# A change to a kernel

A Trainium2 kernel in raw Bass for eight cores. Each change is traced through the code before it is run; then its result is given, and at the end why.

## The inputs

From the reference program:

~~~python
kernel_name = 'mk_conv_preact_d1_conv_nchw96_1f175a'
_drawn_inputs = setup_inputs
def setup_inputs(seed: int = 0):
    np.random.seed(seed)
    _w = jnp.asarray
    def _rec_inputs():
        import jax
        import jax.numpy as jnp
        _gk = jax.random.key(seed)
        x = -0.0002221 + 1 * jax.random.normal(jax.random.fold_in(_gk, 1), (4, 96, 256, 256), jnp.float32)
        return x
    x = _rec_inputs()
    def _L0_conv_setup():
        import jax, jax.numpy as jnp
        import numpy as np
        from jax import lax
        DIM = 96
        HID = int(DIM * 2.0)
        C2 = HID * 2
        P = 8
        B, H, W = (4, 256, 256)
        def _dwconv(x, w):
            return lax.conv_general_dilated(x, w, window_strides=(1, 1), padding='SAME', feature_group_count=x.shape[1], dimension_numbers=('NCHW', 'OIHW', 'NCHW'))
        key = jax.random.key(seed)
        ks = jax.random.split(key, 7)
        x = jax.random.normal(ks[0], (B, DIM, H, W), dtype=jnp.float32)
        w_in = jax.random.normal(ks[1], (C2, DIM), dtype=jnp.float32) * (1.0 / np.sqrt(DIM))
        w_dw = jax.random.normal(ks[2], (C2, 1, 3, 3), dtype=jnp.float32) * (1.0 / 3.0)
        w_dw3 = jax.random.normal(ks[3], (HID, 1, 3, 3), dtype=jnp.float32) * (1.0 / 3.0)
        w_dw5 = jax.random.normal(ks[4], (HID, 1, 5, 5), dtype=jnp.float32) * (1.0 / 5.0)
        fft_filt = jnp.ones((C2, 1, 1, P, P // 2 + 1), dtype=jnp.float32)
        w_out = jax.random.normal(ks[5], (DIM, HID), dtype=jnp.float32) * (1.0 / np.sqrt(HID))
        return {'x': x, 'w_in': w_in, 'w_dw': w_dw, 'w_dw3': w_dw3, 'w_dw5': w_dw5, 'fft_filt': fft_filt, 'w_out': w_out}
    _L0_conv_all = _L0_conv_setup()
    _L0_conv_in = {k: v for k, v in _L0_conv_all.items() if k in ('w_in', 'w_dw', 'w_dw3', 'w_dw5', 'fft_filt', 'w_out', )}
    del _L0_conv_all
    return {
        "x": x,
        "L0_conv_w_in": _L0_conv_in["w_in"],
        "L0_conv_w_dw": _L0_conv_in["w_dw"],
        "L0_conv_w_dw3": _L0_conv_in["w_dw3"],
        "L0_conv_w_dw5": _L0_conv_in["w_dw5"],
        "L0_conv_fft_filt": _L0_conv_in["fft_filt"],
        "L0_conv_w_out": _L0_conv_in["w_out"],
    }
def setup_inputs(seed=0):
    import zlib
    import numpy as np
    out = dict(_drawn_inputs(seed))
    spreads = {'L0_conv_fft_filt': (1.0, 0.2)}
    factors = {}
    for name, (base, spread) in spreads.items():
        noise = np.random.default_rng([zlib.crc32(name.encode()), seed]).standard_normal(out[name].shape)
        drawn = base * np.exp(spread * noise) if base else spread * noise
        out[name] = jnp.asarray(drawn.astype(out[name].dtype))
    for name, factor in factors.items():
        out[name] = (out[name] * factor).astype(out[name].dtype)
    return out
~~~

## The kernel

This version passes the check below.

~~~python
from contextlib import ExitStack
import concourse.bass as bass
from concourse import mybir
F32 = mybir.dt.float32
F32R = mybir.dt.float32r
ALU = mybir.AluOpType
AF = mybir.ActivationFunctionType
B, DIM, H, W = 4, 96, 256, 256
NCORES = 2 * B
HID = 2 * DIM
C2 = 2 * HID
CT = C2 // 128
HALF = H // 2
P8 = 8
F64 = P8 * P8
NR = HALF // P8 + 1
NM = W // P8
NPATCH = NR * NM
NT = HALF // P8
NJ = W // 16 + 1
OFF = 3
TILES = NT * NJ
ABOVE = ((2, 1), (2, 0))
BESIDE = ((0, 3), (0, 4), (2, 1), (2, 0))
KFEAT = 112
NROW, NSIDE, NTOP = 14 * P8, 4 * P8, 48
SIDE = P8 + NSIDE
WIDE = 68
PIECE = 4
PIECES = (NROW + NSIDE + NTOP) // PIECE
CHUNK = 96
COLUMNS = tuple(range(0, NM, 2)) + tuple(range(1, NM, 2))
OWN = NM * NT
KEPT = TILES - NT
GROW = 128 * KEPT + NTOP * NM
EPS = 1e-5
def wait(eng, sem, value):
    if value > 0:
        eng.wait_ge(sem, value)
def dram(tensor, offset, dims):
    return bass.AP(tensor.tensor, offset, dims)
def view(ap, start, dims):
    return bass.AP(ap.tensor, ap.offset + start, [list(ap.ap[0])] + dims)
def stage_spectra(nc, io, keep):
    STEP = 1024
    NSTEP = (H - NR * P8) * W // STEP
    GP = 16
    GROUPS = NPATCH // 2 // GP
    UNIT = 8
    UNITS = NPATCH // 2 // UNIT
    X_RING, P_RING = 5, 4
    PART = NR * P8 / H
    with ExitStack() as ctx:
        sb = lambda name, shape, dt=F32: ctx.enter_context(nc.sbuf_tensor(name, shape, dt))
        sem = lambda name: ctx.enter_context(nc.semaphore(name))
        ps = ctx.enter_context(nc.psum_tensor("psA", [128, 8, 512], F32))
        U_RING = 3
        MEAN, VAR, BIAS, FEAT, FILT = 6, 7, 6, 6, 7
        xhat, w_parts = keep["xhat"], keep["w_parts"]
        xs = sb("xs", [DIM, X_RING, STEP])
        xp = sb("xp", [128, P_RING, GP, DIM])
        stats_rest = sb("stats_rest", [DIM, NSTEP * STEP // 512, 6])
        stats_wave = sb("stats_wave", [DIM, UNITS, 6])
        squares = sb("squares", [DIM, 2 * UNIT, F64 - 1])
        power_act = sb("power_act", [DIM, UNITS // 2])
        stats_zero = sb("stats_zero", [DIM, 2, 6])
        mv = sb("mv", [DIM, 3, 2])
        small = sb("small", [DIM, 14])
        part = sb("part", [DIM, 1])
        mean, power, var, dev, vin, ve, sd, r, step, scale, shift, spread, gap, var_p = (small[:, k:k + 1] for k in range(14))
        power_odd = sb("power_odd", [DIM, 1])[:]
        w_in = sb("w_in", [DIM, C2])
        w_scaled = sb("w_scaled", [DIM, C2])
        group = sb("group", [DIM, DIM])
        mix = sb("mix", [40, F64])
        filt = sb("filt", [40, C2])
        sel3, sel5 = sb("sel3", [81, KFEAT]), sb("sel5", [75, 3, KFEAT])
        q3 = sb("q3", [81, 2, HID])
        q5 = sb("q5", [75, 2, 3, HID])
        dft = sb("dft", [128, 128])
        dft_in = sem("dft_in")
        params = sem("params")
        x_in = [sem(f"x_in{k}") for k in range(X_RING)]
        xp_in = [sem(f"xp_in{k}") for k in range(P_RING)]
        x_used, zero_used = sem("x_used"), sem("zero_used")
        waves_used = [sem("waves_used_dve"), sem("waves_used_act")]
        products = sem("products")
        feat_ps, feat_sb = sem("feat_ps"), sem("feat_sb")
        spectra, kept = sem("spectra"), sem("kept")
        channel, g_mean, g_in, g_var = sem("channel"), sem("g_mean"), sem("g_in"), sem("g_var")
        var_eps, root, shifts, bias_ps = sem("var_eps"), sem("root"), sem("shifts"), sem("bias_ps")
        vchain = sem("vchain")
        block = ctx.enter_context(nc.Block())
        PARAMS = 11
        @block.sync
        def _(sp):
            def load_patches(g):
                wait(sp, spectra, (g - P_RING + 1) * (GP // UNIT))
                sp.dma_start(xp[:, g % P_RING], io["x_patches"][:, g * GP:(g + 1) * GP]).then_inc(xp_in[g % P_RING], 16)
            sp.dma_start(dft[:], io["dft"]).then_inc(dft_in, 16)
            for g in range(P_RING - 1):
                load_patches(g)
            for dst, src in ((q3[:, 0], io["q3a"]), (q3[:, 1], io["q3b"]), (q5[:, 0], io["q5a"]), (q5[:, 1], io["q5b"]),
                             (sel3[:], io["sel3"]), (sel5[:], io["sel5"]), (mix[:], io["mix"]), (filt[:], io["filt"]),
                             (w_in[:], io["w_in"]), (group[:], io["group"]),
                             (xhat[DIM:DIM + 1].rearrange("p f n -> p (f n)"), io["bias_row"])):
                sp.dma_start(dst, src).then_inc(params, 16)
            for g in range(P_RING - 1, GROUPS):
                load_patches(g)
        @block.vector
        def _(v):
            def chain(ins):
                chain.n += 1
                ins.then_inc(vchain, 1)
                v.wait_ge(vchain, chain.n)
            chain.n = 0
            def rest(n):
                v.wait_ge(x_in[n % X_RING], 16 * (n // X_RING + 1))
                for j in range(STEP // 512):
                    ins = v.bn_stats(stats_rest[:, n * (STEP // 512) + j, :], xs[:, n % X_RING, j * 512:(j + 1) * 512])
                ins.then_inc(x_used, 1)
            def waves(u):
                v.wait_ge(kept, u + 1)
                for h in range(2):
                    ins = v.bn_stats(stats_wave[:, u + h, :],
                                     ps[0:DIM, 2 * (u % U_RING) + h].rearrange("p (n f) -> p n f", f=F64)[:, :, 1:])
                ins.then_inc(waves_used[0], 1)
            def zero_frequency(h):
                v.wait_ge(kept, (h + 1) * UNITS // 2)
                v.bn_stats(stats_zero[:, h, :], xhat[0:DIM, 0, h * NPATCH // 2:(h + 1) * NPATCH // 2]).then_inc(zero_used, 1)
            v.memset(part[:], PART)
            for n in range(GROUPS):
                for u in range(n * GP // UNIT, (n + 1) * GP // UNIT):
                    if u % 2 == 0:
                        waves(u)
                    if u < NSTEP:
                        rest(u)
                    if u == NSTEP:
                        v.wait_ge(x_used, NSTEP)
                        v.bn_aggr(mv[:, 0], stats_rest[:].rearrange("p a b -> p (a b)"))
                    if u == UNITS // 2 + 1:
                        zero_frequency(0)
                if n == 2:
                    v.wait_ge(params, 16 * PARAMS)
                    v.tensor_tensor(q3[:, 0], q3[:, 0], q3[:, 1], ALU.mult).then_inc(products, 1)
                    v.tensor_tensor(q5[:, 0], q5[:, 0], q5[:, 1], ALU.mult).then_inc(products, 1)
            zero_frequency(1)
            v.wait_ge(waves_used[0], UNITS // 2)
            v.wait_ge(waves_used[1], UNITS // 2)
            v.bn_aggr(mv[:, 1], stats_wave[:].rearrange("p a b -> p (a b)"))
            v.tensor_reduce(power_odd, power_act[:], mybir.AxisListType.X, ALU.add)
            v.wait_ge(zero_used, 2)
            chain(v.bn_aggr(mv[:, 2], stats_zero[:].rearrange("p a b -> p (a b)")))
            (mean_rest, var_rest), (mean_wave, var_wave), (mean_zero, var_zero) = ((mv[:, k, 0:1], mv[:, k, 1:2]) for k in range(3))
            v.scalar_tensor_tensor(gap, mean_zero, 1 / P8, mean_rest, ALU.mult, ALU.subtract)
            v.scalar_tensor_tensor(power, mean_wave, mean_wave, var_wave, ALU.mult, ALU.add)
            chain(v.scalar_tensor_tensor(var_p, power_odd, (F64 - 1) / 2 / (UNITS // 2 * 2 * UNIT * (F64 - 1)), var_zero, ALU.mult, ALU.add))
            v.scalar_tensor_tensor(mean, gap, PART, mean_rest, ALU.mult, ALU.add).then_inc(channel, 1)
            v.scalar_tensor_tensor(spread, gap, gap, part[:], ALU.mult, ALU.mult)
            chain(v.scalar_tensor_tensor(var_p, power, (F64 - 1) / 2, var_p, ALU.mult, ALU.add))
            chain(v.tensor_scalar(spread, spread, var_rest, 1 - PART, ALU.add, ALU.mult))
            chain(v.scalar_tensor_tensor(var, var_p, PART / F64, spread, ALU.mult, ALU.add))
            v.wait_ge(channel, 1)
            v.wait_ge(g_mean, 1)
            chain(v.tensor_tensor(dev, mean, ps[0:DIM, MEAN, 0:1], ALU.subtract))
            v.scalar_tensor_tensor(vin, dev, dev, var, ALU.mult, ALU.add).then_inc(g_in, 1)
            v.wait_ge(g_var, 1)
            v.tensor_scalar(ve, ps[0:DIM, VAR, 0:1], EPS, None, ALU.add).then_inc(var_eps, 1)
            v.wait_ge(root, 1)
            chain(v.reciprocal(r, sd))
            v.wait_ge(var_eps, 1)
            chain(v.scalar_tensor_tensor(step, r, r, ve, ALU.mult, ALU.mult))
            chain(v.tensor_scalar(step, step, -0.5, 1.5, ALU.mult, ALU.add))
            chain(v.tensor_tensor(scale, r, step, ALU.mult))
            v.scalar_tensor_tensor(shift, ps[0:DIM, MEAN, 0:1], -float(P8), scale, ALU.mult, ALU.mult).then_inc(shifts, 1)
            chain(v.tensor_scalar(w_scaled[:], w_in[:], scale, None, ALU.mult))
            chain(v.tensor_copy(w_parts[0][0:DIM], w_scaled[:]))
            v.tensor_tensor(w_parts[1][0:DIM], w_scaled[:], w_parts[0][0:DIM].bitcast(F32), ALU.subtract)
            v.wait_ge(bias_ps, 1)
            chain(v.tensor_copy(w_parts[0][DIM:DIM + 1], ps[0:1, BIAS, 0:C2]))
            v.tensor_tensor(w_parts[1][DIM:DIM + 1], ps[0:1, BIAS, 0:C2], w_parts[0][DIM:DIM + 1].bitcast(F32), ALU.subtract)
        @block.gpsimd
        def _(pool):
            for n in range(NSTEP):
                wait(pool, x_used, n - X_RING + 1)
                pool.dma_start(xs[:, n % X_RING], io["x_rest"][:, n * STEP:(n + 1) * STEP]).then_inc(x_in[n % X_RING], 16)
        @block.tensor
        def _(pe):
            pe.wait_ge(dft_in, 16)
            for u in range(UNITS):
                g, at = divmod(u * UNIT, GP)
                if at == 0:
                    pe.wait_ge(xp_in[g % P_RING], 16 * (g // P_RING + 1))
                wait(pe, kept, u - U_RING + 1)
                wait(pe, waves_used[(u - U_RING) % 2], (u - U_RING) // 2 + 1)
                for n in range(UNIT):
                    ins = pe.matmul(ps[0:DIM, 2 * (u % U_RING) + n // 4, n % 4 * 128:(n % 4 + 1) * 128], xp[:, g % P_RING, at + n], dft[:],
                                    start=True, stop=True)
                ins.then_inc(spectra, 1)
                if u == 10:
                    pe.wait_ge(products, 2)
                    pe.matmul(ps[0:KFEAT, FEAT, 0:HID], sel3[:], q3[:, 0], start=True, stop=True)
                    for k in range(3):
                        pe.matmul(ps[0:KFEAT, FEAT, HID:2 * HID], sel5[:, k], q5[:, 0, k], start=(k == 0), stop=(k == 2))
                    for ct in range(CT):
                        ins = pe.matmul(ps[:, FILT, ct * F64:(ct + 1) * F64], filt[:, ct * 128:(ct + 1) * 128], mix[:], start=True, stop=True)
                    ins.then_inc(feat_ps, 1)
            pe.wait_ge(feat_sb, 1)
            pe.wait_ge(channel, 1)
            pe.matmul(ps[0:DIM, MEAN, 0:1], group[:], mean, start=True, stop=True).then_inc(g_mean, 1)
            pe.wait_ge(g_in, 1)
            pe.matmul(ps[0:DIM, VAR, 0:1], group[:], vin, start=True, stop=True).then_inc(g_var, 1)
            pe.wait_ge(shifts, 1)
            pe.matmul(ps[0:1, BIAS, 0:C2], shift, w_in[:], start=True, stop=True).then_inc(bias_ps, 1)
        @block.scalar
        def _(act):
            for u in range(UNITS):
                act.wait_ge(spectra, u + 1)
                first = 2 * (u % U_RING)
                act.copy(xhat[0:DIM, :, 2 * UNIT * u:2 * UNIT * (u + 1)],
                         ps[0:DIM, first:first + 2].rearrange("p b (n f) -> p f (b n)", f=F64)).then_inc(kept, 1)
                if u % 2:
                    wait(act, waves_used[1], u // 2)
                    act.activation(squares[:], view(ps[0:DIM, first], 1, [[F64, 2 * UNIT], [1, F64 - 1]]), AF.Square,
                                   accum_out=power_act[:, u // 2:u // 2 + 1]).then_inc(waves_used[1], 1)
                if u == 14:
                    act.wait_ge(feat_ps, 1)
                    act.copy(keep["feat"][:, :, 0], ps[0:KFEAT, FEAT, 0:HID])
                    act.copy(keep["feat"][:, :, 1], ps[0:KFEAT, FEAT, HID:2 * HID])
                    act.copy(keep["filt"][:].rearrange("p c f -> p (c f)"), ps[:, FILT, 0:CT * F64]).then_inc(feat_sb, 1)
            act.wait_ge(var_eps, 1)
            act.activation(sd, ve, AF.Sqrt).then_inc(root, 1)
def stage_mix(nc, keep, scratch):
    FQ = 2
    STEPS = F64 // FQ
    HALVES = NPATCH // 2
    X_RING, Y_RING = 4, 6
    AHEAD = 2
    UNITS = 4
    PASSES = ((0, 0), (1, 0), (0, 1))
    with ExitStack() as ctx:
        sb = lambda name, shape, dt=F32: ctx.enter_context(nc.sbuf_tensor(name, shape, dt))
        sem = lambda name: ctx.enter_context(nc.semaphore(name))
        ps = ctx.enter_context(nc.psum_tensor("psB", [128, 8, 512], F32))
        xhat, w_parts = keep["xhat"], keep["w_parts"]
        xt = [sb(f"xt{k}", [DIM + 1, X_RING, FQ, NPATCH], F32R) for k in ("_high", "_low")]
        y = sb("y", [128, Y_RING, FQ, NPATCH])
        high_set, low_set, mixed = sem("high_set"), sem("low_set"), sem("mixed")
        copied = [sem("copied_dve"), sem("copied_act")]
        stored = [sem(f"y_stored{k}") for k in range(Y_RING)]
        block = ctx.enter_context(nc.Block())
        def copy_unit(eng, scaled, n):
            slot = n // FQ % Y_RING
            wait(eng, stored[slot], all_stored(slot, n // FQ // Y_RING))
            eng.wait_ge(mixed, n + 1)
            bank = 2 * (n % UNITS)
            filt = keep["filt"][:, n // FQ % CT, n // (CT * FQ) * FQ + n % FQ:][:, 0:1]
            scaled(y[:, slot, n % FQ].rearrange("p (h n) -> p h n", h=2), ps[:, bank:bank + 2, 0:HALVES], filt).then_inc(copied[n % 2], 1)
        runs = [[(max(ct * 128, s * HID), min((ct + 1) * 128, (s + 1) * HID), s) for s in range(2)] for ct in range(CT)]
        runs = [[run for run in group if run[0] < run[1]] for group in runs]
        def all_stored(slot, times):
            return 16 * times * len(runs[slot % CT])
        @block.sync
        def _(sp):
            for n in range(STEPS * CT):
                step, ct = divmod(n, CT)
                for k in range(2):
                    sp.wait_ge(copied[k], n + 1)
                for first, last, s in runs[ct]:
                    sp.dma_start(dram(scratch["y"], (((first - s * HID) * F64 + step * FQ) * 2 + s) * NPATCH,
                                      [[F64 * 2 * NPATCH, last - first], [2 * NPATCH, FQ], [1, NPATCH]]),
                                 y[first - ct * 128:last - ct * 128, n % Y_RING]).then_inc(stored[n % Y_RING], 16)
            for k in range(Y_RING):
                sp.wait_ge(stored[k], all_stored(k, STEPS * CT // Y_RING))
        @block.scalar
        def _(act):
            def high(h):
                wait(act, mixed, (h - X_RING + 1) * CT * FQ)
                act.copy(xt[0][:, h % X_RING], xhat[:, h * FQ:(h + 1) * FQ]).then_inc(high_set, 1)
            for h in range(AHEAD):
                high(h)
            for h in range(STEPS):
                for ct in range(CT):
                    copy_unit(act, lambda out, p, filt: act.activation(out, p, AF.Copy, scale=filt), (h * CT + ct) * FQ + 1)
                    if ct == 0 and h + AHEAD < STEPS:
                        high(h + AHEAD)
        @block.vector
        def _(v):
            def low(h):
                v.wait_ge(high_set, h + 1)
                v.tensor_tensor(xt[1][:, h % X_RING], xhat[:, h * FQ:(h + 1) * FQ], xt[0][:, h % X_RING].bitcast(F32), ALU.subtract).then_inc(low_set, 1)
            for h in range(AHEAD):
                low(h)
            for h in range(STEPS):
                for ct in range(CT):
                    copy_unit(v, lambda out, p, filt: v.tensor_scalar(out, p, filt, None, ALU.mult), (h * CT + ct) * FQ)
                    if ct == 1 and h + AHEAD < STEPS:
                        low(h + AHEAD)
        @block.tensor
        def _(pe):
            for n in range(STEPS * CT * FQ):
                h, ct, f = n // (CT * FQ), n // FQ % CT, n % FQ
                pe.wait_ge(low_set, h + 1)
                wait(pe, copied[n % 2], (n - UNITS) // 2 + 1)
                for i, (wk, xk) in enumerate(PASSES):
                    for half in range(2):
                        ins = pe.matmul(ps[:, 2 * (n % UNITS) + half, 0:HALVES], w_parts[wk][:, ct * 128:(ct + 1) * 128],
                                        xt[xk][:, h % X_RING, f, half * HALVES:(half + 1) * HALVES], start=(i == 0), stop=(i == 2))
                ins.then_inc(mixed, 1)
def stage_conv(nc, io, keep, scratch):
    PASSES = ((0, 0), (1, 0), (0, 1))
    D_RING, H_RING, L_RING = 3, 3, 2
    AHEAD = 2
    SMALL_RING = 3
    B_RING = 4
    MAKE_RING = 4
    O_RING = 3
    G_RING = 3
    TOPS = 16
    ROW, LEAD = 24, 8
    MAT = (4 * ROW + LEAD) * P8
    with ExitStack() as ctx:
        sb = lambda name, shape, dt=F32: ctx.enter_context(nc.sbuf_tensor(name, shape, dt))
        sem = lambda name: ctx.enter_context(nc.semaphore(name))
        ps = ctx.enter_context(nc.psum_tensor("psC", [128, 8, 512], F32))
        OUT, TOP = (0, O_RING), (6, 7)
        d = sb("d", [128, D_RING, 2, NPATCH])
        y_high = sb("y_high", [128, H_RING, 2, OWN], F32R)
        y_low = sb("y_low", [128, L_RING, 2, OWN], F32R)
        d_top = sb("d_top", [128, SMALL_RING, 2, NM])
        m_row = sb("m_row", [128, 2 * CHUNK, NROW])
        m_side = sb("m_side", [128, 2 * CHUNK, NSIDE])
        m_tops = sb("m_top", [128, 2 * CHUNK + 1, NTOP])
        m_top = m_tops[:, 0:2 * CHUNK]
        side_pad = sb("side_pad", [128, 2, P8 + 4 * (WIDE - P8)])
        mat = [sb(f"mat{k}", [128, 2, MAT], F32R) for k in ("_high", "_low")]
        shared = sb("shared", [128, B_RING * PIECE * 128])
        basis = shared[0:KFEAT].rearrange("p (n c f) -> p n c f", c=PIECE, f=128)
        gt = shared[:, 0:G_RING * TILES].rearrange("p (n a) -> p n a", a=TILES)
        TOP_AT, SIDE_AT = G_RING * TILES, G_RING * TILES + TOPS * NM
        gt_top = shared[0:NTOP, TOP_AT:SIDE_AT].rearrange("p (t m) -> p t m", m=NM)
        d_side = shared[:, SIDE_AT:SIDE_AT + SMALL_RING * 4 * NT].rearrange("p (n s b r) -> p n s b r", s=2, b=2, r=NT)
        clear = sem("clear_c")
        d_in = [sem(f"d_in{k}") for k in range(D_RING)]
        basis_in = [sem(f"basis_in{k}") for k in range(B_RING)]
        made_ps, made = sem("made_ps"), [sem("made_dve"), sem("made_act")]
        high_set, low_set = sem("high_set_c"), sem("low_set_c")
        mat_high, mat_low = sem("mat_high"), sem("mat_low")
        side_in, small_in, top_done = sem("side_in"), sem("small_in"), sem("top_done")
        side_set = sem("side_set")
        prod = [sem("prod_x1"), sem("prod_x2")]
        gelu_set, gated = sem("gelu_set"), sem("gated")
        top_gelu, top_gated = sem("top_gelu"), sem("top_gated")
        g_out = [sem(f"g_out{k}") for k in range(G_RING)]
        top_out = sem("top_out")
        CLEARS = 4
        block = ctx.enter_context(nc.Block())
        def keep_piece(eng, copy, n):
            k = n % PIECES
            eng.wait_ge(made_ps, n + 1)
            for store, first, size in ((m_row, 0, NROW), (m_side, NROW, NSIDE), (m_top, NROW + NSIDE, NTOP)):
                if first <= k * PIECE < first + size:
                    own_at = k * PIECE - first
                    out = store[:, :, own_at:own_at + PIECE]
            copy(out, view(ps[:], n % MAKE_RING * 1024, [[1, 2 * CHUNK], [256, PIECE]])).then_inc(made[n % 2], 1)
        def own_patches(t):
            return view(d[:, t % D_RING], 0, [[NPATCH, 2], [NR, NM], [1, NT]])
        def split(y, slot):
            return y[:, slot].rearrange("p s (m r) -> p s m r", r=NT)
        def own_rows(p):
            at = 2 * p % CHUNK
            return m_row[:, 2 * at:2 * at + 4]
        def padded(m, p):
            return view(m[:, p % 2], LEAD * P8, [[ROW * P8, 4], [1, NROW]])
        @block.sync
        def _(sp):
            def load(t):
                wait(sp, low_set, t - D_RING + 1)
                wait(sp, small_in, t - D_RING + 1)
                for par in range(2):
                    sp.dma_start(d[par * F64:(par + 1) * F64, t % D_RING].rearrange("p s n -> p (s n)")[:, 0:2 * NPATCH - 1],
                                 dram(scratch["y"], t * F64 * 2 * NPATCH + par, [[2 * NPATCH, F64], [1, 2 * NPATCH - 1]])).then_inc(d_in[t % D_RING], 16)
            def store(t):
                sp.wait_ge(gated, t + 1)
                left = OFF * P8
                sp.dma_start(dram(scratch["g"], t * GROW, [[KEPT, left], [1, KEPT]]), gt[0:left, t % G_RING, 0:KEPT]).then_inc(g_out[t % G_RING], 16)
                sp.dma_start(dram(scratch["g"], t * GROW + left * KEPT, [[KEPT, 128 - left], [1, KEPT]]),
                             gt[left:128, t % G_RING, NT:TILES]).then_inc(g_out[t % G_RING], 16)
                if t % TOPS == TOPS - 1:
                    sp.wait_ge(top_gated, t // TOPS + 1)
                    sp.dma_start(dram(scratch["g"], (t - TOPS + 1) * GROW + 128 * KEPT, [[NM, NTOP], [GROW, TOPS], [1, NM]]),
                                  gt_top).then_inc(top_out, 16)
            def load_basis(n):
                if n % PIECES == 0:
                    for k in range(G_RING):
                        wait(sp, g_out[k], 32 * (n // PIECES * CHUNK // G_RING))
                    wait(sp, top_out, 16 * (n // PIECES * CHUNK // TOPS))
                wait(sp, made_ps, n - B_RING + 1)
                sp.dma_start(basis[:, n % B_RING], io["basis"][n % PIECES]).then_inc(basis_in[n % B_RING], 16)
            for n in range(B_RING):
                load_basis(n)
            for t in range(D_RING - 1):
                load(t)
            for n in range(B_RING, PIECES):
                load_basis(n)
            for t in range(HID):
                if t + D_RING - 1 < HID:
                    load(t + D_RING - 1)
                if t:
                    store(t - 1)
                if t and t % CHUNK == 0:
                    for k in range(PIECES):
                        load_basis(t // CHUNK * PIECES + k)
            store(HID - 1)
            for k in range(G_RING):
                sp.wait_ge(g_out[k], 32 * (HID // G_RING))
            sp.wait_ge(top_out, 16 * (HID // TOPS))
        @block.tensor
        def _(pe):
            def make(n):
                pe.wait_ge(basis_in[n % B_RING], 16 * (n // B_RING + 1))
                wait(pe, made[n % 2], (n - MAKE_RING) // 2 + 1)
                chunk = n // PIECES
                for c in range(PIECE):
                    ins = pe.matmul(view(ps[:], n % MAKE_RING * 1024 + c * 256, [[1, 2 * CHUNK]]), basis[:, n % B_RING, c],
                                    keep["feat"][:, chunk * CHUNK:(chunk + 1) * CHUNK].rearrange("p t s -> p (t s)"), start=True, stop=True)
                ins.then_inc(made_ps, 1)
            def tiles(t, s):
                ch = 2 * (t % 2) + s
                out = ps[:, OUT[s] + t % O_RING, 0:TILES]
                parts = (y_high[:, t % H_RING, s], y_low[:, t % L_RING, s])
                for q, j in enumerate((1, 1, 0)):
                    start = (ch * ROW + 8 * q) * P8
                    for i, (mk, yk) in enumerate(PASSES):
                        pe.matmul(out[:, j * NT:(j + NJ - 1) * NT], mat[mk][:, t // 2 % 2, start:start + 128],
                                  parts[yk][:, q % 2 * (NJ - 1) * NT:(q % 2 + 1) * (NJ - 1) * NT],
                                  start=(q == 0 and i == 0), stop=False, skip_group_check=True)
            def side(t, s):
                out = ps[:, OUT[s] + t % O_RING, 0:TILES]
                at = (2 * (t % 2) + s) * (WIDE - P8)
                pe.matmul(view(out[0:WIDE], 0, [[(NJ - 1) * NT, 2], [1, NT]]), side_pad[:, t // 2 % 2, at:at + WIDE],
                          d_side[:, t % SMALL_RING, s], start=False, stop=True, skip_group_check=True).then_inc(prod[s], 1)
            def top(t, s):
                at, slot = t % TOPS * NM, 2 * (t % CHUNK) + s
                return pe.matmul(ps[0:2 * NTOP, TOP[s], at:at + NM], m_tops[:, slot:slot + 2], d_top[:, t % SMALL_RING, s], start=True, stop=True)
            for t in range(HID):
                if t % CHUNK == 0:
                    wait(pe, gated, t)
                    wait(pe, top_gated, t // TOPS)
                    for k in range(PIECES):
                        make(t // CHUNK * PIECES + k)
                    pe.wait_ge(clear, CLEARS)
                pe.wait_ge(mat_low, t // 2 + 1)
                pe.wait_ge(low_set, t + 1)
                pe.wait_ge(small_in, t + 1)
                wait(pe, gelu_set, t - O_RING + 1)
                tiles(t, 0)
                wait(pe, gated, t - O_RING + 1)
                tiles(t, 1)
                pe.wait_ge(side_set, t // 2 + 1)
                side(t, 0)
                side(t, 1)
                wait(pe, top_gated, t // TOPS)
                top(t, 0)
                top(t, 1).then_inc(top_done, 1)
        @block.scalar
        def _(act):
            def high(t):
                act.wait_ge(d_in[t % D_RING], 32 * (t // D_RING + 1))
                wait(act, prod[1], t - H_RING + 1)
                act.copy(split(y_high, t % H_RING), own_patches(t)).then_inc(high_set, 1)
            def matrices(p):
                act.wait_ge(made[0], (2 * p // CHUNK + 1) * PIECES // 2)
                wait(act, prod[1], 2 * (p - 1))
                act.copy(padded(mat[0], p), own_rows(p)).then_inc(mat_high, 1)
            def gelu(t):
                act.wait_ge(prod[0], t + 1)
                wait(act, g_out[t % G_RING], 32 * (t // G_RING))
                act.activation(gt[:, t % G_RING], ps[:, OUT[0] + t % O_RING, 0:TILES], AF.Gelu).then_inc(gelu_set, 1)
                if t % TOPS == TOPS - 1:
                    act.wait_ge(top_done, t + 1)
                    wait(act, top_out, 16 * (t // TOPS))
                    act.activation(gt_top.rearrange("p t m -> p (t m)"), ps[0:NTOP, TOP[0]], AF.Gelu).then_inc(top_gelu, 1)
            act.wait_ge(clear, CLEARS)
            for t in range(AHEAD):
                high(t)
            for t in range(HID):
                if t % CHUNK == 0:
                    for k in range(1, PIECES, 2):
                        keep_piece(act, act.copy, t // CHUNK * PIECES + k)
                    matrices(t // 2)
                if t + AHEAD < HID:
                    high(t + AHEAD)
                if t % 2 == 0 and (t + 2) % CHUNK:
                    matrices(t // 2 + 1)
                gelu(t)
        @block.vector
        def _(v):
            def low(t):
                v.wait_ge(high_set, t + 1)
                wait(v, prod[1], t - L_RING + 1)
                v.tensor_tensor(split(y_low, t % L_RING), own_patches(t), split(y_high, t % H_RING).bitcast(F32), ALU.subtract).then_inc(low_set, 1)
            def matrices(p):
                v.wait_ge(mat_high, p + 1)
                v.tensor_tensor(padded(mat[1], p), own_rows(p), padded(mat[0], p).bitcast(F32), ALU.subtract).then_inc(mat_low, 1)
            def gate(t):
                v.wait_ge(prod[1], t + 1)
                v.wait_ge(gelu_set, t + 1)
                v.scalar_tensor_tensor(gt[:, t % G_RING], ps[:, OUT[1] + t % O_RING, 0:TILES], 0.0, gt[:, t % G_RING], ALU.max, ALU.mult).then_inc(gated, 1)
                if t % TOPS == TOPS - 1:
                    v.wait_ge(top_gelu, t // TOPS + 1)
                    v.scalar_tensor_tensor(gt_top.rearrange("p t m -> p (t m)"), ps[0:NTOP, TOP[1]], 0.0,
                                           gt_top.rearrange("p t m -> p (t m)"), ALU.max, ALU.mult).then_inc(top_gated, 1)
            for t in range(HID):
                if t % CHUNK == 0:
                    for k in range(0, PIECES, 2):
                        keep_piece(v, v.tensor_copy, t // CHUNK * PIECES + k)
                    low(t)
                    matrices(t // 2)
                    low(t + 1)
                if t % CHUNK + AHEAD < CHUNK:
                    low(t + AHEAD)
                if t % 2 == 0 and (t + 2) % CHUNK:
                    matrices(t // 2 + 1)
                gate(t)
        @block.gpsimd
        def _(pool):
            for k in range(2):
                pool.memset(mat[k][:].bitcast(F32), 0.0).then_inc(clear, 1)
            pool.memset(side_pad[:], 0.0).then_inc(clear, 1)
            pool.memset(m_tops[:, 2 * CHUNK], 0.0).then_inc(clear, 1)
            pool.wait_ge(clear, CLEARS)
            for t in range(HID):
                if t % CHUNK == 0:
                    pool.wait_ge(made[0], (t // CHUNK + 1) * PIECES // 2)
                    pool.wait_ge(made[1], (t // CHUNK + 1) * PIECES // 2)
                if t % 2 == 0:
                    wait(pool, prod[1], t - 2)
                    at = 2 * (t % CHUNK)
                    pool.tensor_copy(view(side_pad[:, t // 2 % 2], P8, [[WIDE - P8, 4], [1, NSIDE]]), m_side[:, at:at + 4]).then_inc(side_set, 1)
                pool.wait_ge(d_in[t % D_RING], 32 * (t // D_RING + 1))
                wait(pool, top_done, t - SMALL_RING + 1)
                own, k = d[:, t % D_RING], t % SMALL_RING
                pool.tensor_copy(d_side[:, k], view(own, 0, [[NPATCH, 2], [(NM - 1) * NR, 2], [1, NT]])).then_inc(side_in, 1)
                pool.wait_ge(side_in, t + 1)
                pool.tensor_copy(d_top[0:64, k], own[0:64, :, 0:NR * (NM - 1) + 1:NR])
                first = lambda m: NR * m - 1
                pool.tensor_copy(d_top[64:128, k, :, 0:NM // 2], own[64:128, :, first(NM // 2):first(NM):NR])
                pool.tensor_copy(d_top[64:128, k, :, NM // 2:NM - 1], own[64:128, :, first(1):first(NM // 2):NR])
                pool.tensor_copy(d_top[64:128, k, :, NM - 1:NM], own[0:64, :, 0:1]).then_inc(small_in, 1)
                pool.wait_ge(small_in, t + 1)
def stage_out(nc, io, keep, scratch):
    STEP = 1024
    RING, P_RING = 6, 4
    spans = [(at, min(STEP, GROW - at)) for at in range(0, GROW, STEP)]
    with ExitStack() as ctx:
        sb = lambda name, shape: ctx.enter_context(nc.sbuf_tensor(name, shape, F32))
        sem = lambda name: ctx.enter_context(nc.semaphore(name))
        ps = ctx.enter_context(nc.psum_tensor("psD", [128, P_RING, STEP], F32))
        w_out = sb("w_out", [DIM, 2, DIM])
        g = sb("g", [DIM, RING, 2, STEP])
        xr = sb("xr", [DIM, RING, STEP])
        w_out_in = sem("w_out_in")
        g_in = [sem(f"gd_in{k}") for k in range(RING)]
        x_in = [sem(f"xd_in{k}") for k in range(RING)]
        rectified, summed, added = sem("rectified"), sem("summed"), sem("added")
        out_st = [sem(f"out_st{k}") for k in range(RING)]
        block = ctx.enter_context(nc.Block())
        @block.sync
        def _(sp):
            sp.dma_start(w_out[:], io["w_out"]).then_inc(w_out_in, 16)
            for n, (at, size) in enumerate(spans):
                k = n % RING
                wait(sp, summed, n - RING + 1)
                sp.dma_start(g[:, k, :, 0:size], dram(scratch["g"], at, [[GROW, DIM], [DIM * GROW, 2], [1, size]])).then_inc(g_in[k], 16)
                wait(sp, out_st[k], 16 * (n // RING))
                sp.dma_start(xr[:, k, 0:size], io["x_tiles"][:, at:at + size]).then_inc(x_in[k], 16)
        @block.scalar
        def _(act):
            def rectify(n):
                act.wait_ge(g_in[n % RING], 16 * (n // RING + 1))
                part = g[:, n % RING, :, 0:spans[n][1]]
                act.activation(part, part, AF.Relu).then_inc(rectified, 1)
            rectify(0)
            for n, (at, size) in enumerate(spans):
                if n + 1 < len(spans):
                    rectify(n + 1)
                act.wait_ge(added, n + 1)
                act.dma_start(io["out"][:, at:at + size], xr[:, n % RING, 0:size]).then_inc(out_st[n % RING], 16)
            for k in range(RING):
                act.wait_ge(out_st[k], 16 * len(range(k, len(spans), RING)))
        @block.tensor
        def _(pe):
            pe.wait_ge(w_out_in, 16)
            for n, (at, size) in enumerate(spans):
                pe.wait_ge(rectified, n + 1)
                wait(pe, added, n - P_RING + 1)
                for c in range(0, size, 512):
                    for kt in range(2):
                        ins = pe.matmul(ps[0:DIM, n % P_RING, c:c + 512], w_out[:, kt], g[:, n % RING, kt, c:c + 512], start=(kt == 0), stop=(kt == 1))
                ins.then_inc(summed, 1)
        @block.vector
        def _(v):
            for n, (at, size) in enumerate(spans):
                v.wait_ge(summed, n + 1)
                v.wait_ge(x_in[n % RING], 16 * (n // RING + 1))
                part = xr[:, n % RING, 0:size]
                v.tensor_tensor(part, ps[0:DIM, n % P_RING, 0:size], part, ALU.add).then_inc(added, 1)
def build(nc, io):
    with ExitStack() as ctx:
        sb = lambda name, shape: ctx.enter_context(nc.sbuf_tensor(name, shape, F32))
        keep = {"feat": sb("feat", [KFEAT, HID, 2])}
        scratch = {
            "y": nc.dram_tensor("y_d", [HID, F64 * 2 * NPATCH], F32).ap(),
            "g": nc.dram_tensor("g_d", [HID, GROW], F32).ap(),
        }
        with ExitStack() as early:
            keep["filt"] = early.enter_context(nc.sbuf_tensor("filt_f", [128, CT, F64], F32))
            keep["xhat"] = early.enter_context(nc.sbuf_tensor("xhat", [DIM + 1, F64, NPATCH], F32))
            keep["w_parts"] = [early.enter_context(nc.sbuf_tensor(f"w{k}", [DIM + 1, C2], F32R)) for k in ("_high", "_low")]
            stage_spectra(nc, io, keep)
            stage_mix(nc, keep, scratch)
        stage_conv(nc, io, keep, scratch)
        stage_out(nc, io, keep, scratch)
def frequencies():
    import numpy as np
    i = np.arange(P8)
    done, rows, mix = set(), [], []
    for u in range(P8):
        for v in range(P8 // 2 + 1):
            twin = (-u % P8, -v % P8)
            if (u, v) in done:
                continue
            done |= {(u, v), twin}
            angle = 2 * np.pi * (u * i[:, None] + v * i[None, :]) / P8
            take = np.zeros((P8, P8 // 2 + 1))
            if v in (0, P8 // 2):
                take[u, v] += 0.5
                take[twin[0], v] += 0.5
            else:
                take[u, v] = 1
            waves = [np.cos(angle) / P8] if twin == (u, v) else [np.cos(angle) * 2 ** 0.5 / P8, np.sin(angle) * 2 ** 0.5 / P8]
            rows += waves
            mix += [take] * len(waves)
    return np.array(rows).reshape(F64, F64), np.array(mix).reshape(F64, 40)
def feature_sums():
    import numpy as np
    sums = []
    for n, low in ((3, 1), (5, 0)):
        sel = np.zeros((3, 3, n, n, KFEAT), np.float32)
        for a, b, x, z in np.ndindex(3, 3, n, n):
            row, a2, b2 = sel[a, b, x, z], x + low, z + low
            row[(a + a2) * 7 + b + b2] = 1
            if (a, a2) in ABOVE:
                row[49 + 7 * ABOVE.index((a, a2)) + b + b2] = 1
            if (b, b2) in BESIDE:
                row[63 + 7 * BESIDE.index((b, b2)) + a + a2] = 1
            if (a, a2) in ABOVE and (b, b2) in BESIDE:
                row[91 + 4 * ABOVE.index((a, a2)) + BESIDE.index((b, b2))] = 1
        sums.append(sel.reshape(-1, KFEAT))
    return sums
def feature_basis(waves):
    import numpy as np
    taps = np.zeros((KFEAT, NROW + NSIDE + NTOP, 2, P8, P8))
    beside = {(W - 1, W - 1): 0, (W - 2, W - 1): 1, (0, 0): 2, (1, 0): 3}
    def put(col, r, i, j, d, e, above=None, side=None):
        if 0 <= d < 7 and 0 <= e < 7:
            taps[d * 7 + e, col, r, i, j] += 1
            if above is not None:
                taps[49 + 7 * above + e, col, r, i, j] -= 1
            if side is not None:
                taps[63 + 7 * side + d, col, r, i, j] -= 1
            if above is not None and side is not None:
                taps[91 + 4 * above + side, col, r, i, j] += 1
    for r, i, j in np.ndindex(2, P8, P8):
        for p in range(P8):
            for n in range(14):
                put((13 - n) * P8 + p, r, i, j, P8 * r + i - p, j - n + 6)
            for k, side in enumerate((3, 2, 0, 1)):
                if j == (0 if side > 1 else P8 - 1) and 0 <= P8 * r + i - p < 7:
                    taps[63 + 7 * side + P8 * r + i - p, NROW + k * P8 + p, r, i, j] -= 1
        for p in range(OFF):
            above = p if i == 0 and p < 2 else None
            for c in range(P8):
                put(NROW + NSIDE + p * P8 + c, r, i, j, i - p + OFF, P8 * r + j - c, above)
                out, at = (W - 5 + c, W - P8 + j) if c < 5 else (c - 5, j)
                if (c < 5) == (r == 0):
                    put(NROW + NSIDE + 24 + p * P8 + c, r, i, j, i - p + OFF, at - out + OFF, above, beside.get((out, at)))
    by_wave = np.einsum("kcrx,fx->kcrf", taps.reshape(KFEAT, -1, 2, F64), waves)
    return by_wave.reshape(KFEAT, PIECES, PIECE, 128).transpose(1, 0, 2, 3)
def constants():
    import numpy as np
    waves, take = frequencies()
    sum3, sum5 = feature_sums()
    values = {
        "group": np.kron(np.eye(DIM // 3), np.full((3, 3), 1 / 3)),
        "dft": np.kron(np.eye(2), waves.T),
        "mix": take.T,
        "sel3": sum3,
        "sel5": sum5.reshape(3, 75, KFEAT).transpose(1, 0, 2),
        "basis": feature_basis(waves),
        "bias_row": np.concatenate([np.ones((1, NPATCH)), np.zeros((1, (F64 - 1) * NPATCH))], 1),
    }
    return {k: np.ascontiguousarray(v, dtype=np.float32) for k, v in values.items()}
def tile_order(img):
    import numpy as np
    left = 16 - OFF
    wide = np.concatenate([img[:, :, W - left:], img, img[:, :, :OFF]], 2)
    tiles = wide[:, OFF:OFF + HALF].reshape(DIM, NT, P8, NJ, 16)[..., ::-1].transpose(0, 4, 2, 3, 1)
    tiles = np.concatenate([tiles[:, :OFF, :, :-1], tiles[:, OFF:, :, 1:]], 1).reshape(DIM, -1)
    right = wide[:, :OFF, 16:].reshape(DIM, OFF, NM, P8).transpose(0, 1, 3, 2)[..., COLUMNS].reshape(DIM, -1)
    corner = np.concatenate([img[:, :, W - 5:], img[:, :, :OFF]], 2)
    corner = np.repeat(corner[:, :OFF].reshape(DIM, OFF * P8, 1), NM, 2).reshape(DIM, -1)
    return np.ascontiguousarray(np.concatenate([tiles, right, corner], 1))
def image_order(out):
    import numpy as np
    kept = out[:, :128 * KEPT].reshape(DIM, 16, P8, NJ - 1, NT)
    tiles = np.zeros((DIM, 16, P8, NJ, NT), out.dtype)
    tiles[:, :OFF, :, :-1], tiles[:, OFF:, :, 1:] = kept[:, :OFF], kept[:, OFF:]
    tiles = tiles[:, ::-1].transpose(0, 4, 2, 3, 1).reshape(DIM, HALF, NJ * 16)[:, :, 16 - OFF:W + 16 - OFF]
    top = out[:, 128 * KEPT:].reshape(DIM, 2, OFF, P8, NM)
    rows = top[:, 0][..., np.argsort(COLUMNS)].transpose(0, 1, 3, 2).reshape(DIM, OFF, W)
    rows = np.concatenate([rows[:, :, :W - P8], top[:, 1, :, :, NM - 1]], 2)
    rows = np.concatenate([rows[:, :, W - OFF:], rows[:, :, :W - OFF]], 2)
    return np.concatenate([rows, tiles[:, :HALF - OFF]], 1)
def core_arrays(core, x, w_in, w_dw, w_dw3, w_dw5, filt, w_out):
    import numpy as np
    img, lower = x[core // 2], core % 2
    if lower:
        img, w_dw, w_dw3, w_dw5 = (a[..., ::-1, :] for a in (img, w_dw, w_dw3, w_dw5))
        filt = filt[..., -np.arange(P8) % P8, :]
    patches = img[:, :NR * P8].reshape(DIM, NR, P8, NM, P8).transpose(3, 1, 2, 4, 0)[list(COLUMNS)]
    dw = w_dw.reshape(2, HID, 9).transpose(0, 2, 1)
    dw3, dw5 = w_dw3.reshape(HID, 9).T, w_dw5.reshape(HID, 25).T
    q5 = lambda a: a.reshape(3, 75, HID).transpose(1, 0, 2)
    arrays = {
        "x_rest": img[:, NR * P8:].reshape(DIM, -1),
        "x_patches": patches.reshape(NPATCH // 2, 128, DIM).transpose(1, 0, 2),
        "x_tiles": tile_order(img),
        "w_in": w_in.T,
        "w_out": w_out.T.reshape(2, DIM, DIM).transpose(1, 0, 2),
        "filt": filt.reshape(C2, 40).T,
        "q3a": np.repeat(dw[0], 9, 0), "q3b": np.concatenate([dw3] * 9),
        "q5a": q5(np.repeat(dw[1], 25, 0)), "q5b": q5(np.concatenate([dw5] * 9)),
    }
    return {k: np.ascontiguousarray(v) for k, v in arrays.items()}
def kernel(x, L0_conv_w_in, L0_conv_w_dw, L0_conv_w_dw3, L0_conv_w_dw5, L0_conv_fft_filt, L0_conv_w_out):
    import numpy as np
    from concourse.bass_utils import run_bass_kernel_spmd
    weights = [np.asarray(a) for a in (L0_conv_w_in, L0_conv_w_dw, L0_conv_w_dw3, L0_conv_w_dw5, L0_conv_fft_filt, L0_conv_w_out)]
    x = np.asarray(x)
    fixed = constants()
    maps = [{f"in_{k}": v for k, v in {**core_arrays(core, x, *weights), **fixed}.items()} for core in range(NCORES)]
    nc = bass.Bass("TRN2", target_bir_lowering=False)
    io = {k[3:]: nc.dram_tensor(k, v.shape, F32, kind="ExternalInput").ap() for k, v in maps[0].items()}
    io["out"] = nc.dram_tensor("out_0", (DIM, GROW), F32, kind="ExternalOutput").ap()
    build(nc, io)
    res = run_bass_kernel_spmd(nc, maps, core_ids=list(range(NCORES)))
    out = np.empty((B, DIM, H, W), np.float32)
    for core in range(NCORES):
        rows = image_order(res.results[core]["out_0"])
        if core % 2:
            out[core // 2, :, HALF:] = rows[:, ::-1]
        else:
            out[core // 2, :, :HALF] = rows
    return out
~~~

## The check

Each version is built for the chip and then run in the instruction-level simulator with its race detector on. The run must end, and the outputs must be finite and agree with the reference within bounds. A version can fail by a data race, a semaphore race, a deadlock, NaN or inf, wrong values, a read of memory that it has not written, or a refusal by the build. The simulator fills memory that was never written with NaN and refuses most reads of bytes that still belong to an earlier tile.

## Change 1, to the kernel above

~~~diff
--- before.py
+++ after.py
@@ -399,13 +399,13 @@
                 sp.dma_start(basis[:, n % B_RING], io["basis"][n % PIECES]).then_inc(basis_in[n % B_RING], 16)
             for n in range(B_RING):
                 load_basis(n)
-            for t in range(D_RING - 1):
+            for t in range(D_RING):
                 load(t)
             for n in range(B_RING, PIECES):
                 load_basis(n)
             for t in range(HID):
-                if t + D_RING - 1 < HID:
-                    load(t + D_RING - 1)
+                if t + D_RING < HID:
+                    load(t + D_RING)
                 if t:
                     store(t - 1)
                 if t and t % CHUNK == 0:
~~~

### Trace

1. Inventory of the diff, one hunk in `stage_conv`, `block.sync`.
 - `for t in range(D_RING)`: the prologue issues load(0), load(1), load(2), where it issued only 0 and 1. It touches `d` slot 2 and `d_in[2]`.
 - `if t + D_RING < HID: load(t + D_RING)`: trip t issues load(t+3) in place of load(t+2). It touches slot t%3, the waits on `low_set` and `small_in`, and the place of those waits ahead of `store(t - 1)` and `load_basis`.
 - No shape, ring depth, PSUM bank or other engine's code changes.

2. Prologue. In load(2), `wait(sp, low_set, t - D_RING + 1)` has value 0, so `wait` emits nothing; the same holds for `small_in`. Slot 2 has no earlier tenant in this stage, and the two DMAs add 32 to `d_in[2]`. The reader's wait for t=2 is `d_in[t % D_RING], 32 * (t // D_RING + 1)` = 32, the full count of both. Closed.

3. Coverage. Trips 0..188 issue load(3)..load(191); with the prologue that is 192 loads, each once. Trip 189 gives 192 < 192, false. Closed.

4. Does load(t+3) overwrite `d` too early? Its thresholds are t+1 on both semaphores. Trip 0: load(3) writes slot 0 after `low_set` ≥ 1 and `small_in` ≥ 1. low(0) comes after high(0) by `v.wait_ge(high_set, t + 1)`, so both split reads of slot 0 have ended. `small_in` sits on Pool's last copy of the tile. The Trainium skill (GPSIMD) warns that consecutive Pool instructions do not act as a barrier between cores; here the earlier copies read `d` on the cores that own those partitions, and each core finishes its share before it goes on. The final copy reads partitions 0:64 itself and carries the increment. The threshold for a given tile is unchanged, so no new overlap appears. `d_in[0]` gets its second 32 only after the first wait on it was passed. Closed.

5. Can SP make progress within chunk 0? Before the main loop all 48 basis pieces are issued (PIECES = (112+32+48)/4 = 48), and each depends only on `made_ps`.
 - Trip 0: load(3) needs low(0), which Vector runs after its chunk-0 `keep_piece` calls; all basis loads for those have already been issued.
 - Trip 50: load(53) needs `low_set` ≥ 51, i.e. low(50), issued by Vector in its trip 48. That requires `prod[1]` ≥ 49. The Activation side's gelu(48) needs g_out from store(45), issued in SP trip 46. Pool's tile 50 needs `top_done` ≥ 48. All are satisfied from earlier SP work.
 - Trip 95: load(98) needs `low_set` ≥ 96; low(95) is issued in Vector trip 93, as 93 + 2 < 96. `small_in` ≥ 96 is Pool's trip 95, still in chunk 0. Passes.

6. The chunk boundary, SP trip 96. The order is load(99), then store(95), then `load_basis(48..95)`. load(99) waits `low_set` ≥ 97, which is low(96). Who issues low(96)? In Vector trip 94 the guard `t % CHUNK + AHEAD < CHUNK` is 96 < 96, false; trip 95 is false also. So low(96) comes only in trip 96, after `keep_piece(v, v.tensor_copy, ...)` for pieces 48, 50, ..., 94.
 keep_piece(48) does `eng.wait_ge(made_ps, n + 1)` = 49. PE's make(48) does `pe.wait_ge(basis_in[n % B_RING], 16 * (n // B_RING + 1))` = 16·13 = 208 on `basis_in[0]`. Chunk 0 supplied 12 pieces to that slot: 192. The thirteenth is load_basis(48), which SP issues after load(99).

7. Does another path break this cycle? The basis ring is not prefetched across chunks: the pre-loop ends at PIECES, and the only later call is under `if t and t % CHUNK == 0`, behind the load. The second wait of load(99), `small_in` ≥ 97, is blocked likewise: Pool's trip 96 first waits `made[0]` ≥ 48 and `made[1]` ≥ 48, and chunk 0 supplied only 24 to each. In the former order trip 96 issued load(98), with threshold 96, which chunk 0's low(95) and Pool's trip 95 satisfy; the extra step of lookahead crosses the boundary.

8. Weighing. The prologue, slot reuse and counts hold, and tiles 0..95 run. At trip 96 SP waits for Vector's low(96), Vector for `made_ps` 49, PE for `basis_in[0]` 208, and SP alone can supply that, later in its own queue. This cycle depends on no timing, and no earlier race or bad read was found. The forecast is a deadlock at the start of the second chunk.

Verdict before the run: it deadlocks (chance of passing: 2 in 100).

### Result

The version deadlocked.

~~~text
DeadlockException: Deadlock detected!
simulate(): machine quiescent with 5 timeline(s) still parked — deadlock:
  Core 0: SP waits for DVE, DVE waits for PE, PE waits for SP.
  Core 0: SP is stuck at I-4188 (EventSemaphore, just before kernel.py:381): low_set_c (Sem152) is 96 and must be >= 97. DVE I-13441 (TensorTensor, kernel.py:502) would add 1, but comes 50 instructions after I-13391, where DVE is stuck; 95 more instructions would add to it.
  Core 0: DVE is stuck at I-13391 (EventSemaphore, just before kernel.py:365): made_ps (Sem148) is 48 and must be >= 49. PE I-8025 (Matmult, kernel.py:425) would add 1, but comes 5 instructions after I-8020, where PE is stuck; 47 more instructions would add to it.
  Core 0: PE is stuck at I-8020 (EventSemaphore, just before kernel.py:425): basis_in0 (Sem144) is 192 and must be >= 208. SP I-4202 (DMACopy, kernel.py:399) would add 16, but comes 14 instructions after I-4188, where SP is stuck; 11 more instructions would add to it.
  Core 0: ACT is stuck at I-11879 (EventSemaphore, just before kernel.py:365): made_ps (Sem148) is 48 and must be >= 50. PE I-8025 (Matmult, kernel.py:425) would add 1, but comes 5 instructions after I-8020, where PE is stuck; 47 more instructions would add to it.
  Core 0: PL is stuck at I-15087 (EventSemaphore, just before kernel.py:540): made_dve (Sem149) is 24 and must be >= 48. DVE I-13392 (TensorCopy, kernel.py:365) would add 1, but comes 1 instruction after I-13391, where DVE is stuck; 23 more instructions would add to it.
~~~

## Trying a fix

Step 6 found it: SP parked before load(99) with low_set_c 96 of 97, DVE on made_ps 48 of 49, PE on basis_in0 192 of 208. A repair must place the boundary load behind `load_basis`, leaving the longer lookahead in every other trip.

~~~diff
--- before.py
+++ after.py
@@ -405,11 +405,13 @@
                 load_basis(n)
             for t in range(HID):
-                if t + D_RING < HID:
+                turn = t > 0 and t % CHUNK == 0
+                if t + D_RING < HID and not turn:
                     load(t + D_RING)
                 if t:
                     store(t - 1)
-                if t and t % CHUNK == 0:
+                if turn:
                     for k in range(PIECES):
                         load_basis(t // CHUNK * PIECES + k)
+                    load(t + D_RING)
             store(HID - 1)
             for k in range(G_RING):
~~~

At trip 96 SP now issues store(95) and pieces 48 to 95 first, so low(96) and Pool's tile 96 can run and release load(99). Each tile is still loaded once under the same slot waits. In other trips load(t+3) needs low(t), which needs gate(t-3) and at most store(t-6), already issued. The main risk is an ordering hidden behind the first deadlock in chunk 1; tiles 97 and 98 are loaded beforehand, so it looks small. Chance of passing: 94 in 100.

The patched version passed the check.

The run confirms that the boundary deadlock is gone; no chip run was made, and the prologue's load(2) was not tested alone. At trip 96 the patch puts load(99) behind the basis loads. "A repair must place" is too strong: with `d_side` moved out of `shared`, where the basis loads would overwrite it, DVE and Pool could instead prepare tile 96 before their chunk waits. "needs gate(t-3) and at most store(t-6)" fails at trips 97 to 100: low(97) follows gate(95), and low(97) to low(100) all stand behind chunk 1's pieces, whose basis loads wait for store(95). SP has issued all of that by then, so the conclusion holds.

## Why change 1 failed

The deciding rule comes from the code: SP's waits stand in program order and nobody else supplies the basis. Before the change SP looked 2 tiles ahead, so at trip 96 load(98) asked for `low_set` and `small_in` ≥ 96, which chunk 0 supplies; the first load to ask for work of the new chunk came at trip 97, behind the basis loads. A chip would hang too: the Trainium skill's page on hangs names an unsatisfiable set of semaphore waits as a cause.

The trace in hindsight. The forecast of a deadlock was right, and steps 6 and 7 decided it. Recounted, one sentence is false, in step 4: the earlier copies do not all read `d` on the cores that own those partitions. In a Pool compute instruction the cores are counted from the operand's start partition, so the copies from `own[64:128]` run on the same cores as those from `own[0:64]`. The step's conclusion stands: those cores also run the final copy, later in their order, and the copy to `d_side` is waited for through `side_in`. The deadlock does not turn on it.

The failing run could not test slot reuse from trip 96 on; the patched version ran both chunks under the same slot waits and passed. That `low_set` reached 96 bears out step 5 on progress within chunk 0.

To carry over. When a prefetch on a queue is moved further ahead, recompute its wait, above all where the order of work changes, as at a chunk boundary, and check that the instruction meeting it does not depend on work queued behind the prefetch.
